# A change to a kernel

A Trainium2 kernel in Tile for eight cores. Each change is traced through the code before it is run; then its result is given, and at the end why.

## The inputs

From the reference program:

~~~python
kernel_name = 'mk_conv_preact_d2_conv_nchw128_cc8285'
~~~

The reference program's inputs, by name, type and shape, before any split over the cores:

~~~text
x: bfloat16 [8, 128, 128, 128]
L0_conv_f: bfloat16 [12]
L1_conv_a1: bfloat16 [1, 128, 64, 2]
L1_conv_b1: bfloat16 [64, 128, 32, 2]
L1_conv_c1: bfloat16 [32, 64, 32, 2]
L1_conv_d1: bfloat16 [32, 64, 1, 2]
L1_conv_a2: bfloat16 [1, 128, 64, 2]
L1_conv_b2: bfloat16 [64, 128, 32, 2]
L1_conv_c2: bfloat16 [32, 64, 32, 2]
L1_conv_d2: bfloat16 [32, 64, 1, 2]
~~~

## The kernel

This version passes the check below.

~~~python
from contextlib import ExitStack
import ml_dtypes
import numpy as np
import concourse.bass as bass
from concourse import mybir
from concourse.kernels.custom_comms.mesh import tile_mesh_alltoall_device
from concourse.libnrt import CoreAddress, get_dma_mask_from_physical, logical_to_physical_core_id
BF = mybir.dt.bfloat16
F32 = mybir.dt.float32
AF = mybir.ActivationFunctionType
ALU = mybir.AluOpType
AX = mybir.AxisListType
GROUPS = [list(range(8))]
WIN = (0, 118, 138)
QWIN = (0, 4, 9, 13)
OCOL = ((0, 59, 0), (59, 118, 0), (118, 128, 49))
def input_shard_spec():
    q = ("core_b", "hbm")
    return {
        "x": (("core_a", "core_b", "hbm"), None, None, None),
        "L1_conv_c1": (None, q, None, None),
        "L1_conv_c2": (None, q, None, None),
    }
def _slot_kx():
    kx = np.zeros(128)
    for s in range(8):
        for t in range(16):
            kx[s * 16 + t] = 16 * s + t if s < 4 else -(16 * (7 - s) + t + 1)
    return kx
def _consts():
    n = np.arange(128)
    w = 2 * np.pi / 128
    parts = {}
    parts["flip"] = np.eye(128)[::-1]
    parts["ident"] = np.eye(128)
    kk = np.arange(65)
    parts["fh"] = np.concatenate([np.cos(w * np.outer(n, kk)), -np.sin(w * np.outer(n, kk[1:64]))], 1)
    ky = np.arange(64)
    c, s = np.cos(w * np.outer(n, ky)), np.sin(w * np.outer(n, ky))
    hv = (slice(0, 32), slice(32, 64))
    parts["mr"] = np.concatenate([m for z in hv for m in (c[:, z], -s[:, z], c[:, z], -s[:, z])], 1)
    parts["mi"] = np.concatenate([m for z in hv for m in (s[:, z], c[:, z], -s[:, z], -c[:, z])], 1)
    kx = _slot_kx()
    hp = n.reshape(4, 4, 8).transpose(1, 0, 2).reshape(-1)
    parts["fc"] = np.cos(w * np.outer(kx, hp))
    parts["fs"] = np.sin(w * np.outer(kx, hp))
    al = np.where(ky == 0, 1.0, 2.0)[:, None] / 16384
    rc, rs = al * np.cos(w * np.outer(ky, n)), -al * np.sin(w * np.outer(ky, n))
    parts["rw"] = np.concatenate([rc, rs], 0)
    parts["g4"] = (n[:, None] // 4 == n[None, :] // 4).astype(float)
    off, o = {}, 0
    for k in parts:
        off[k] = (o, o + parts[k].shape[1])
        o += parts[k].shape[1]
    return np.concatenate(list(parts.values()), 1).astype(ml_dtypes.bfloat16), off
class Evac:
    def __init__(self, nc):
        self.nc, self.a, self.v = nc, 0.0, 0.0
    def pick(self, n):
        ca, cv = 0.833 * n + 60, 1.04 * n + 75
        if self.a + ca <= self.v + cv:
            self.a += ca
            return True
        self.v += cv
        return False
    def copy(self, out, in_, n, scale=None):
        nc = self.nc
        if self.pick(n):
            nc.scalar.activation(out, in_, AF.Copy, scale=1.0 if scale is None else scale)
        elif scale is None:
            nc.vector.tensor_copy(out, in_)
        else:
            nc.vector.tensor_scalar(out, in_, scale, None, op0=ALU.mult)
    def pair(self, moves):
        nc = self.nc
        ca, cv = (sum(r * n + k for _, _, n in moves) for r, k in ((0.833, 60), (1.04, 75)))
        act = self.a + ca <= self.v + cv
        if act:
            self.a += ca
        else:
            self.v += cv
        for out, in_, _ in moves:
            if act:
                nc.scalar.activation(out, in_, AF.Copy)
            else:
                nc.vector.tensor_copy(out, in_)
    def relu(self, out, in_, n, scale):
        nc = self.nc
        if self.pick(n):
            nc.scalar.activation(out, in_, AF.Relu, scale=scale)
        else:
            nc.vector.tensor_scalar(out, in_, 0.0, scale, op0=ALU.max, op1=ALU.mult)
def kernel(tc, ins, outs):
    eng = mybir.EngineType
    with tc.manual_schedule(engines={eng.PE, eng.Activation, eng.DVE, eng.Pool, eng.SP}):
        _body(tc, ins, outs[0])
def _in_turn(items):
    for _, unit in sorted(items, key=lambda it: it[0]):
        unit()
def _body(tc, ins, out):
    nc = tc.nc
    xin = ins["x"]
    c1n, off1 = _consts()
    zeros = nc.inline_tensor(np.zeros((2, 256), ml_dtypes.bfloat16), name="zeros")
    pad = nc.dram_tensor("padded_taps", [520], BF)
    ctab1 = nc.inline_tensor(c1n, name="ctab1")
    x1d = nc.dram_tensor("x1_scratch", [128, 128, 128], BF)
    ev = Evac(nc)
    mm = nc.tensor.matmul
    with ExitStack() as top:
        kp = top.enter_context(tc.sbuf_pool(name="keep", bufs=1))
        big_a = kp.tile([128, 16384], BF, name="big_a")
        big_b = kp.tile([128, 16384], BF, name="big_b")
        big_e = kp.tile([128, 16384], BF, name="big_e")
        cst1 = kp.tile([128, c1n.shape[1]], BF, name="cst1")
        C = {k: cst1[:, a:b] for k, (a, b) in off1.items()}
        ones = kp.tile([128, 1], BF, name="ones")
        ones32 = kp.tile([128, 128], F32, name="ones32")
        epst = kp.tile([128, 1], F32, name="epst")
        gt = kp.tile([128, 2, 16, 64], BF, name="gt")
        bt = kp.tile([128, 16, 2, 128], BF, name="bt")
        ma_r = kp.tile([128, 256], BF, name="ma_r")
        ma_i = kp.tile([128, 256], BF, name="ma_i")
        q2 = kp.tile([128, 128], F32, name="q2")
        r2 = kp.tile([128, 1], F32, name="r2")
        m2 = kp.tile([128, 1], F32, name="m2")
        xv = big_a[:].rearrange("p (c w) -> p c w", c=128)
        a1v = big_b[:].rearrange("p (k c) -> p k c", k=128)
        def wgen(pp, tag, ch, q):
            y0 = 8 * ch
            wc = (big_e if ch % 2 == 0 else big_a)[:].rearrange("p (f r i) -> p f r i", f=128, r=2)
            pss = [pp.tile([128, 2, 256], F32, name="pw", tag=tag, bufs=6) for _ in range(2)]
            for e in range(2):
                for hf in range(2):
                    sl = slice(64 * hf, 64 * hf + 64)
                    mm(pss[hf][:, e, :], bt[sl, q, e, :], gt[sl, :, :, y0 : y0 + 8], start=True, stop=True)
            for hf in range(2):
                i0 = 4 * q + 2 * hf
                ev.copy(wc[:, :, :, i0 : i0 + 2], pss[hf][:].rearrange("p e (r f) -> p f r e", r=2), 512)
        with tc.sbuf_pool(name="pa", bufs=2) as pa, tc.psum_pool(name="pps", bufs=2) as pp:
            ue = pa.tile([128, 394], BF, name="ue", bufs=1)
            uf = pa.tile([128, 266], BF, name="uf", bufs=1)
            tf = pa.tile([128, 118], BF, name="tf", bufs=1)
            def row(q, n0, n, src):
                q.dma_start(out=bass.AP(pad, n0, [[1, n]]), in_=src)
            row(nc.scalar, 254, 12, bass.AP(ins["L0_conv_f"][:].tensor, 0, [[1, 12]]))
            row(nc.scalar, 0, 254, zeros[0, :254])
            row(nc.gpsimd, 266, 254, zeros[1, :254])
            def load_x(g, q):
                q.dma_start(out=xv[:, 8 * g : 8 * g + 8, :], in_=xin[0, 8 * g : 8 * g + 8].rearrange("c h w -> h c w"))
            load_x(0, nc.sync)
            nc.scalar.preload_act_table(AF.Sqrt)
            nc.scalar.dma_start(out=cst1[:], in_=ctab1[:, :])
            load_x(1, nc.sync)
            nc.sync.dma_start(out=uf[:], in_=bass.AP(pad, 0, [[2, 128], [1, 266]]))
            nc.sync.dma_start(out=tf[:], in_=bass.AP(pad, 138, [[1, 128], [1, 118]]))
            for g in range(2, 4):
                load_x(g, nc.sync)
            pid = nc.partition_id()
            for g in range(4, 16):
                load_x(g, nc.sync)
            a_nat = pa.tile([128, 64, 2], BF, name="a_nat", bufs=1)
            b_nat = pa.tile([128, 64, 32, 2], BF, name="b_nat", bufs=1)
            c_nat = pa.tile([32, 16, 32, 2], BF, name="c_nat", bufs=1)
            d_nat = pa.tile([64, 64, 2], BF, name="d_nat", bufs=1)
            def load_w(n, rev):
                nc.sync.dma_start(out=a_nat[:], in_=ins[f"L1_conv_a{n}"][0])
                csrc = ins[f"L1_conv_c{n}"][:]
                if rev:
                    csrc = bass.AP(csrc.tensor, 15 * 64, [[1024, 32], [-64, 16], [2, 32], [1, 2]])
                nc.sync.dma_start(out=c_nat[:], in_=csrc)
                for h in range(2):
                    nc.sync.dma_start(
                        out=d_nat[32 * h : 32 * h + 32], in_=ins[f"L1_conv_d{n}"][:].rearrange("k y u r -> k y (u r)")
                    )
                nc.sync.dma_start(out=b_nat[:], in_=ins[f"L1_conv_b{n}"][:].rearrange("i c j r -> c i j r"))
            with tc.If(pid < 4) as cmp:
                load_w(1, False)
            with cmp.Else():
                load_w(2, True)
            tw = pa.tile([128, 99], BF, name="tw", bufs=1)
            el = pa.tile([128, 128], BF, name="el", bufs=1)
            nc.vector.memset(ones[:], 1.0)
            nc.vector.memset(ones32[:], 1.0)
            nc.vector.memset(epst[:], 1e-5)
            mean = pa.tile([128, 32], F32, name="mean", bufs=1)
            rstd = pa.tile([128, 32], F32, name="rstd", bufs=1)
            def square(g, tag, act=False):
                sq = pa.tile([128, 8, 128], BF, name=tag, bufs=3 if tag == "sq" else 2)
                xg = xv[:, 8 * g : 8 * g + 8, :]
                if act:
                    ev.a += 905
                    nc.scalar.activation(sq[:], xg, AF.Square)
                else:
                    nc.gpsimd.tensor_tensor(sq[:], xg, xg, op=ALU.mult)
                return sq
            sums = pa.tile([128, 2, 128], F32, name="sums", bufs=1)
            def gn1_sums(g, sq):
                ps = pp.tile([128, 512], F32, name="pst", tag="po")
                for j in range(8):
                    mm(ps[:, j : j + 1], xv[:, 8 * g + j, :], ones[:], start=True, stop=True)
                for j in range(8):
                    mm(ps[:, 8 + j : 9 + j], sq[:, j, :], ones[:], start=True, stop=True)
                nc.vector.tensor_copy(
                    sums[:, :, 8 * g : 8 * g + 8], ps[:, :16].rearrange("p (s c) -> p s c", s=2)
                )
            def gn1_steps(g0, n):
                ng, k0 = 2 * n, 2 * g0
                mv, rv = mean[:, k0 : k0 + ng], rstd[:, k0 : k0 + ng]
                t = {}
                def a():
                    pt = pp.tile([128, 2, 8 * n], F32, name="ps_tot", tag="po")
                    mm(pt[:], ones32[:], sums[:, :, 8 * g0 : 8 * (g0 + n)], start=True, stop=True)
                    t["g"] = pa.tile([128, 2, ng], F32, name="gsum")
                    nc.vector.tensor_reduce(
                        t["g"][:], pt[:].rearrange("p s (g k) -> p s g k", k=4), axis=AX.X, op=ALU.add
                    )
                def b():
                    nc.vector.tensor_scalar(mv, t["g"][:, 0, :], 1.0 / 65536, None, op0=ALU.mult)
                def c():
                    t["m"] = pa.tile([128, ng], F32, name="msq")
                    nc.vector.tensor_tensor(t["m"][:], mv, mv, op=ALU.mult)
                def d():
                    t["v"] = pa.tile([128, ng], F32, name="var")
                    nc.vector.scalar_tensor_tensor(
                        t["v"][:], t["g"][:, 1, :], 1.0 / 65536, t["m"][:], op0=ALU.mult, op1=ALU.subtract
                    )
                def e():
                    nc.vector.tensor_scalar(t["v"][:], t["v"][:], 0.0, None, op0=ALU.max)
                def f():
                    nc.scalar.activation(t["v"][:], t["v"][:], AF.Sqrt, bias=epst[:])
                def h():
                    nc.vector.reciprocal(rv, t["v"][:])
                return [a, b, c, d, e, f, h]
            xns = {}
            def center(g, engine):
                xn = xns[g] = pa.tile([128, 8, 128], BF, name="xn")
                if engine is nc.vector:
                    for j in range(2):
                        sl, k = slice(4 * j, 4 * j + 4), 2 * g + j
                        engine.tensor_scalar(
                            xn[:, sl, :],
                            xv[:, 8 * g + 4 * j : 8 * g + 4 * j + 4, :],
                            mean[:, k : k + 1],
                            None,
                            op0=ALU.subtract,
                        )
                    return
                engine.tensor_tensor(
                    xn[:].rearrange("p (a b) w -> p a (b w)", a=2),
                    xv[:, 8 * g : 8 * g + 8, :].rearrange("p (a b) w -> p a (b w)", a=2),
                    mean[:, 2 * g : 2 * g + 2].unsqueeze(2).to_broadcast([128, 2, 512]),
                    op=ALU.subtract,
                )
            sq0 = square(0, "sq", act=True)
            gn1_sums(0, sq0)
            sqs = [square(1, "sq", act=True)]
            uw = pa.tile([128, 3, 128], BF, name="uw", bufs=1)
            pu = pp.tile([128, 512], F32, name="pu", tag="pm", bufs=6)
            pv = pp.tile([128, 512], F32, name="pv", tag="pm", bufs=6)
            for u in range(3):
                mm(pu[:, 128 * u : 128 * u + 128], uf[:, WIN[u] : WIN[u] + 128], C["flip"], start=True, stop=True)
            mm(pv[:, :59], C["flip"], tf[:, 0:118:2], start=True, stop=True)
            for q in range(4):
                c0 = 2 + 32 * q
                mm(pv[:, 59 + 10 * q : 69 + 10 * q], C["flip"], tf[:, c0 : c0 + 20 : 2], start=True, stop=True)
            mm(pv[:, 128:394], C["flip"], uf[:], start=True, stop=True)
            steps = gn1_steps(0, 1)
            steps[0]()
            steps[1]()
            center(0, nc.vector)
            nc.scalar.activation(uw[:].rearrange("p u h -> p (u h)"), pu[:, :384], AF.Copy)
            nc.vector.tensor_copy(tw[:], pv[:, :99])
            pe = pp.tile([128, 512], F32, name="pe", tag="pm", bufs=6)
            for u, (o0, o1, t0) in enumerate(OCOL):
                mm(pe[:, o0:o1], uw[:, u, :], tw[:, t0 : t0 + o1 - o0], start=True, stop=True)
            nc.vector.tensor_copy(ue[:, :266], pv[:, 128:394])
            nc.vector.tensor_scalar(ue[:, 266:394], pe[:, :128], 2.0, None, op0=ALU.mult)
            nc.scalar.activation(el[:], pe[:, :128], AF.Copy, scale=0.02)
            for step in steps[2:]:
                step()
            sqs += [square(g, "sq", act=True) for g in (2, 3)]
            def weight_units():
                units = []
                wt = {}
                def prep():
                    md = wt["md"] = pa.tile([64, 2, 64], BF, name="md", bufs=1)
                    nc.gpsimd.tensor_copy(md[0:32, 0, :], d_nat[0:32, :, 0])
                    nc.gpsimd.tensor_copy(md[0:32, 1, :], d_nat[0:32, :, 1])
                    nc.gpsimd.tensor_copy(md[32:64, 0, :], d_nat[32:64, :, 1])
                    nc.gpsimd.tensor_scalar(md[32:64, 1, :], d_nat[32:64, :, 0], -1.0, None, op0=ALU.mult)
                    sg = wt["sg"] = pa.tile([128, 2], F32, name="sg", bufs=1)
                    nc.gpsimd.memset(sg[:], -1.0)
                    nc.gpsimd.memset(sg[0:32, 0:1], 1.0)
                    sg2 = wt["sg2"] = pa.tile([128, 1], F32, name="sg2", bufs=1)
                    nc.gpsimd.memset(sg2[:], -1.0)
                    nc.gpsimd.memset(sg2[0:64, :], 1.0)
                    cp = wt["cp"] = pa.tile([32, 16, 2, 32], BF, name="cp", bufs=1)
                    nc.gpsimd.tensor_copy(cp[:], c_nat[:].rearrange("j t k r -> j t r k"))
                    ap = wt["ap"] = pa.tile([128, 2, 64], BF, name="ap", bufs=1)
                    nc.gpsimd.tensor_copy(ap[:], a_nat[:].rearrange("o i r -> o r i"))
                    wt["bp"] = pa.tile([128, 16, 2, 2, 64], BF, name="bp", bufs=1)
                    wt["st"] = pa.tile([64, 16, 2, 2, 32], BF, name="st", bufs=1)
                units.append(prep)
                def bperm(h, e, r):
                    def f():
                        nc.gpsimd.tensor_copy(
                            wt["bp"][:, :, e, h, 32 * r : 32 * r + 32],
                            b_nat[:].rearrange("c (q z) j r -> c q z j r", z=4)[:, :, 2 * h + e, :, r],
                        )
                    return f
                units += [bperm(h, e, r) for h in range(2) for e in range(2) for r in range(2)]
                def s_unit(rj, t0):
                    def f():
                        i32 = C["ident"][0:32, 0:32]
                        cp, st = wt["cp"], wt["st"]
                        ps = pp.tile([128, 512], F32, name="ps_s", tag="pm", bufs=6)
                        psv = ps[:64, :256].rearrange("p (t j) -> p t j", t=8)
                        for t in range(8):
                            if rj == 0:
                                mm(psv[:, t, :], cp[:, t0 + t].rearrange("j r k -> j (r k)"), i32, start=True, stop=True)
                            else:
                                mm(psv[0:32, t, :], cp[:, t0 + t, 1, :], i32, start=True, stop=True)
                                mm(psv[32:64, t, :], cp[:, t0 + t, 0, :], i32, start=True, stop=True)
                        ev.copy(
                            st[:, t0 : t0 + 8, :, rj, :],
                            psv.unsqueeze(2).to_broadcast([64, 8, 2, 32]),
                            512,
                            scale=wt["sg"][:64, rj : rj + 1],
                        )
                    return f
                units += [s_unit(rj, t0) for rj in range(2) for t0 in (0, 8)]
                def g_unit(q):
                    def f():
                        ps = pp.tile([128, 512], F32, name="ps_g", tag="pm", bufs=6)
                        for t in range(4):
                            mm(
                                ps[:, 128 * t : 128 * t + 128],
                                wt["st"][:, 4 * q + t].rearrange("p a b j -> p (a b j)"),
                                wt["md"][:].rearrange("p r y -> p (r y)"),
                                start=True,
                                stop=True,
                            )
                        ev.copy(
                            gt[:, :, 4 * q : 4 * q + 4, :].rearrange("p r t y -> p t r y"),
                            ps[:].rearrange("p (t r y) -> p t r y", t=4, r=2),
                            512,
                        )
                    return f
                units += [g_unit(q) for q in range(4)]
                def b_unit(q):
                    def f():
                        ps = pp.tile([128, 512], F32, name="ps_b", tag="pm", bufs=6)
                        for n in range(4):
                            mm(
                                ps[:, 128 * n : 128 * n + 128],
                                wt["bp"][:, q + n // 2, n % 2].rearrange("c h f -> c (h f)"),
                                C["ident"],
                                start=True,
                                stop=True,
                            )
                        ev.copy(bt[:, q : q + 2].rearrange("p a b c -> p (a b c)"), ps[:], 512)
                    return f
                units += [b_unit(q) for q in range(0, 16, 2)]
                def a_unit():
                    ap, sg2 = wt["ap"], wt["sg2"]
                    ps = pp.tile([128, 512], F32, name="ps_a", tag="pm", bufs=6)
                    mm(ps[:, 0:128], ap[:].rearrange("o r i -> o (r i)"), C["ident"], start=True, stop=True)
                    mm(ps[0:64, 128:256], ap[:, 1, :], C["ident"], start=True, stop=True)
                    mm(ps[64:128, 128:256], ap[:, 0, :], C["ident"], start=True, stop=True)
                    ev.copy(ma_r[:, 0:128], ps[:, 0:128], 128, scale=sg2[:])
                    ev.copy(ma_r[:, 128:256], ps[:, 128:256], 128)
                    ev.copy(ma_i[:, 0:128], ps[:, 128:256], 128, scale=-1.0)
                    ev.copy(ma_i[:, 128:256], ps[:, 0:128], 128, scale=sg2[:])
                units.append(a_unit)
                return units
            at, alt, zt, bst, b3t = {}, {}, {}, {}, {}
            def s1(g, j):
                if j == 0:
                    at[g] = pa.tile([128, 8 * 266], BF, name="a")
                    alt[g] = pa.tile([128, 8, 128], BF, name="al", bufs=3)
                ps = pp.tile([128, 394], F32, name="p1", tag="pm", bufs=6)
                mm(ps[:], xns[g][:, j, :], ue[:], start=True, stop=True)
                ev.pair([(at[g][:, 266 * j : 266 * j + 266], ps[:, :266], 266), (alt[g][:, j, :], ps[:, 266:394], 128)])
            def s2(g, i):
                if i == 0:
                    zt[g] = pa.tile([128, 18, 266], BF, name="z")
                    bst[g] = pa.tile([128, 2, 1064], BF, name="bs")
                s = min(118 * i, 2000)
                ps = pp.tile([128, 266], F32, name="py", tag="pm", bufs=6)
                mm(ps[:], at[g][:, s : s + 128], ue[:, :266], start=True, stop=True)
                ev.relu(zt[g][:, i, :], ps[:], 266, 3.96)
            def s3(g, blk, u):
                nb = 354 if blk < 2 else 351
                ps = pp.tile([128, 354], F32, name="pb", tag="pm", bufs=6)
                for k in range(6):
                    i = 6 * blk + k
                    n, t0 = (59, 0) if i < 17 else (56, 3)
                    mm(
                        ps[:, 59 * k : 59 * k + n],
                        zt[g][:, i, WIN[u] : WIN[u] + 128],
                        tw[:, t0 : t0 + n],
                        start=True,
                        stop=True,
                    )
                ev.copy(bst[g][:, u, 354 * blk : 354 * blk + nb], ps[:, :nb], nb)
            def s3r(g):
                b3 = b3t[g] = pa.tile([128, 295], BF, name="b3")
                ps = pp.tile([128, 295], F32, name="pr", tag="pm", bufs=6)
                for k in range(5):
                    for q in range(4):
                        i = QWIN[q] + k
                        n, t0 = (59, 0) if i < 17 else (56, 3)
                        mm(
                            ps[32 * q : 32 * q + 32, 59 * k : 59 * k + n],
                            zt[g][:, i, 234:266],
                            tw[:, t0 : t0 + n],
                            start=True,
                            stop=True,
                        )
                ev.copy(b3[:, :292], ps[:, :292], 292)
            po = {}
            def s4(g, k):
                if k % 4 == 0:
                    po[g] = pp.tile([128, 4, 128], F32, name="po4", tag="po")
                ps = po[g]
                i = k % 4
                mm(ps[:, i, :], alt[g][:, k, :], el[:], start=True, stop=False)
                for u, (o0, o1, t0) in enumerate(OCOL[:2]):
                    mm(
                        ps[:, i, o0:o1],
                        bst[g][:, u, 133 * k : 133 * k + 128],
                        tw[:, t0 : t0 + o1 - o0],
                        start=False,
                        stop=False,
                    )
                q = k // 2
                f0 = 133 * k - 59 * QWIN[q]
                mm(
                    ps[:, i, 118:128],
                    b3t[g][:, f0 : f0 + 128],
                    tw[:, 59 + 10 * q : 69 + 10 * q],
                    start=False,
                    stop=True,
                )
                if i == 3:
                    xs = xv[:, 8 * g + k - 3 : 8 * g + k + 1, :]
                    n = 2 * g + k // 4
                    nc.vector.scalar_tensor_tensor(xs, ps[:], rstd[:, n : n + 1], xs, op0=ALU.mult, op1=ALU.add)
                    ev.v += 607
            def f1(g, j):
                c0 = 8 * g + j
                ps = pp.tile([128, 4, 128], F32, name="pf1", tag="po")
                for i in range(4):
                    mm(ps[:, i, :], xv[:, c0 + i, :], C["fh"], start=True, stop=True)
                ev.copy(a1v[:, :, c0 : c0 + 4], ps[:].rearrange("p c k -> p k c"), 512)
            sq2 = {}
            def post(g):
                nc.sync.dma_start(
                    out=x1d[8 * g : 8 * g + 8].rearrange("c h w -> h c w"), in_=xv[:, 8 * g : 8 * g + 8, :]
                )
                sq2[g] = square(g, "sq2")
            def q2sum(g):
                ps = pp.tile([128, 512], F32, name="pq", tag="po")
                for j in range(8):
                    mm(ps[:, j : j + 1], sq2[g][:, j, :], ones[:], start=True, stop=True)
                nc.vector.tensor_copy(q2[:, 8 * g : 8 * g + 8], ps[:, :8])
                ev.v += 120
            def warm(n):
                pd = pp.tile([128, 512], F32, name="pd", tag="po")
                for _ in range(n):
                    mm(pd[:], C["ident"], cst1[:, :512], start=True, stop=True)
            wu = weight_units()
            gsq = {}
            for tick in range(19):
                it = []
                def put(pos, f, *a):
                    it.append((pos, lambda: f(*a)))
                g = tick
                if g < 16:
                    for j in range(8):
                        put((j + 0.5) / 8, s1, g, j)
                if tick == 0:
                    for k in (1, 2, 3):
                        put(0.1 + 0.1 * k, gn1_sums, k, sqs[k - 1])
                for t0, n, g0, p0, dp in ((0, 3, 1, 0.5, 0.05), (2, 4, 4, 0.31, 0.06), (7, 8, 8, 0.05, 0.1)):
                    if tick == t0:
                        for k, step in enumerate(gn1_steps(g0, n)):
                            put(p0 + dp * k, step)
                if g + 1 < 16:
                    put(0.6 if tick == 0 else 0.52, center, g + 1, nc.gpsimd)
                for pair, t0 in ((4, 0), (6, 1), (8, 2), (10, 3), (12, 4), (14, 5)):
                    for k in range(2):
                        if tick == t0:
                            pos = (0.01, 0.95)[k] if tick == 0 else 0.01 + 0.5 * k
                            act = k == 1 and tick > 0
                            put(pos, lambda g=pair + k, act=act: gsq.__setitem__(g, square(g, "sq", act=act)))
                        if tick == t0 + 1:
                            put(0.08 + 0.13 * k, lambda g=pair + k: gn1_sums(g, gsq[g]))
                g = tick - 1
                if 0 <= g < 16:
                    for i in range(18):
                        put((i + 0.5) / 18, s2, g, i)
                    for u in range(2):
                        put(0.44 + 0.1 * u, s3, g, 0, u)
                        put(0.78 + 0.1 * u, s3, g, 1, u)
                g = tick - 2
                if 0 <= g < 16:
                    for u in range(2):
                        put(0.11 + 0.08 * u, s3, g, 2, u)
                    put(0.07, s3r, g)
                    for k in range(4):
                        put(0.25 + 0.04 * k, s4, g, k)
                        put(0.47 + 0.04 * k, s4, g, 4 + k)
                    put(0.66, f1, g, 0)
                    put(0.87, f1, g, 4)
                    put(0.91, post, g)
                g = tick - 3
                if 0 <= g < 16:
                    put(0.2, q2sum, g)
                if tick == 18:
                    put(0.19, warm, 2)
                if tick >= 17:
                    for k in range(8 if tick == 17 else 4):
                        q = k if tick == 17 else 8 + k
                        put((k + 0.3) / 8, wgen, pp, "pm", 0, q)
                if 5 <= tick < 14 and wu:
                    for k in range(3):
                        if wu:
                            put(0.3 + 0.3 * k, wu.pop(0))
                _in_turn(it)
            pq = pp.tile([128, 512], F32, name="pq2", tag="po")
            mm(pq[:, 0:1], a1v[:, 0, :], ones[:], start=True, stop=True)
            mm(pq[:, 1:2], q2[:], ones32[:, 0:1], start=True, stop=True)
            s2t = pa.tile([128, 2], F32, name="s2t", bufs=1)
            nc.vector.tensor_copy(s2t[:], pq[:, :2])
            ev.v += 1500
            wgen(pp, "pm", 0, 12)
            g4 = pa.tile([128, 128], F32, name="g4", bufs=1)
            nc.vector.tensor_copy(g4[:], C["g4"])
            pt = pp.tile([128, 512], F32, name="pt2", tag="po")
            warm(1)
            mm(pt[:, :2], g4[:], s2t[:], start=True, stop=True)
            wgen(pp, "pm", 0, 13)
            warm(5)
            mv2 = pa.tile([128, 2], F32, name="mv2", bufs=1)
            nc.vector.tensor_scalar(mv2[:], pt[:, :2], 1.0 / 65536, None, op0=ALU.mult)
            v2 = pa.tile([128, 1], F32, name="v2", bufs=1)
            nc.vector.tensor_tensor(v2[:], mv2[:, 0:1], mv2[:, 0:1], op=ALU.mult)
            nc.vector.tensor_tensor(v2[:], mv2[:, 1:2], v2[:], op=ALU.subtract)
            nc.vector.tensor_scalar(v2[:], v2[:], 0.0, None, op0=ALU.max)
            nc.scalar.activation(v2[:], v2[:], AF.Sqrt, bias=epst[:])
            nc.vector.reciprocal(r2[:], v2[:])
            nc.vector.tensor_scalar(m2[:], mv2[:, 0:1], -16384.0, None, op0=ALU.mult)
        pb = top.enter_context(tc.sbuf_pool(name="pb", bufs=2, reuse_waits="tile"))
        big_c = pb.tile([128, 16384], BF, name="big_c", bufs=1)
        big_d = pb.tile([128, 16384], BF, name="big_d", bufs=1)
        xf = big_c[:].rearrange("p (z l f) -> p z l f", z=2, l=128)
        with tc.psum_pool(name="pbp", bufs=2, reuse_waits="tile") as pp:
            def f2(z, i):
                ks = [0] if i < 0 else list(range(4 * i + 1, 4 * i + 5))
                ps = pp.tile([128, 4, 128], F32, name="pf2", tag="pw", bufs=6)
                cols = slice(128 * z, 128 * z + 128)
                for j, k in enumerate(ks):
                    edge = k in (0, 64)
                    mm(ps[:, j, :], a1v[:, k, :], C["mr"][:, cols], start=True, stop=edge)
                    if not edge:
                        mm(ps[:, j, :], a1v[:, 64 + k, :], C["mi"][:, cols], start=False, stop=True)
                if i < 0:
                    nc.vector.tensor_scalar(xf[:, z, 0, :], ps[:, 0, 0:64], r2[:], None, op0=ALU.mult)
                    if z == 0:
                        nc.vector.tensor_scalar(
                            xf[:, 0, 0, 0:1], ps[:, 0, 0:1], m2[:], r2[:], op0=ALU.add, op1=ALU.mult
                        )
                    return
                k0 = 4 * i + 1
                l0 = (7 - (4 * i) // 16) * 16 + (4 * i) % 16
                if i < 15:
                    pos = xf[:, z, k0 : k0 + 4, :]
                    both = bass.AP(pos.tensor, pos.offset, [pos.ap[0], [64 * (l0 - k0), 2], *pos.ap[1:]])
                    ev.copy(both, ps[:].rearrange("p k (s f) -> p s k f", s=2), 512, scale=r2[:])
                else:
                    nc.vector.tensor_scalar(xf[:, z, k0 : k0 + 3, :], ps[:, :3, 0:64], r2[:], None, op0=ALU.mult)
                    nc.vector.tensor_scalar(xf[:, z, l0 : l0 + 4, :], ps[:, :, 64:128], r2[:], None, op0=ALU.mult)
            for z in range(2):
                for i in range(-1, 16):
                    f2(z, i)
                    if z == 0 and i in (2, 6):
                        wgen(pp, "pw", 0, 14 + (i == 6))
                    if z == 1 and i % 2:
                        wgen(pp, "pw", 1, (i + 1) // 2)
                half = slice(8192 * z, 8192 * z + 8192)
                tile_mesh_alltoall_device(
                    tc,
                    big_d[:, half].rearrange("p (s f) -> p s f", s=8),
                    big_c[:, half].rearrange("p (s f) -> p s f", s=8),
                    replica_groups=GROUPS,
                )
            xr = big_d[:].rearrange("p (z b t r y) -> p z t y r b", z=2, b=8, t=16, r=2)
            osend = big_b[:].rearrange("p (h o r y) -> p h o r y", h=8, o=128, r=2)
            pts = {}
            def mix(ch, y2):
                wc = (big_e if ch % 2 == 0 else big_a)[:].rearrange("p (f m) -> p f m", f=128)
                if y2 == 0:
                    pts[ch] = pb.tile([128, 8, 2, 8, 16], BF, name="pt", bufs=3)
                ps = pp.tile([128, 512], F32, name="pmx", tag="px" if ch < 7 else "pw", bufs=2 if ch < 7 else 6)
                for n in range(32):
                    t, y = n // 2, 2 * y2 + n % 2
                    mm(
                        ps[:, 16 * n : 16 * n + 16],
                        wc[:, t * 8 + y],
                        xr[:, ch // 4, t, 8 * (ch % 4) + y],
                        start=True,
                        stop=True,
                    )
                ev.copy(
                    pts[ch][:, 2 * y2 : 2 * y2 + 2].rearrange("p y r b t -> p y (r b) t"),
                    ps[:].rearrange("p (t y m) -> p y m t", t=16, y=2),
                    512,
                )
            def astage(ch, y2):
                ps = pp.tile([128, 2, 256], F32, name="pa2", tag="px" if ch < 7 else "pw", bufs=2 if ch < 7 else 6)
                for e in range(2):
                    for ri, ma in ((0, ma_r), (1, ma_i)):
                        mm(
                            ps[:, e, :],
                            pts[ch][:, 2 * y2 + e, ri].rearrange("p b t -> p (b t)"),
                            ma[:],
                            start=ri == 0,
                            stop=ri == 1,
                        )
                ev.copy(osend[:, ch, :, :, 2 * y2 : 2 * y2 + 2], ps[:].rearrange("p e (r o) -> p o r e", r=2), 512)
            def exchange(ch, cuts=(0, 2048)):
                src = big_b[:, 2048 * ch : 2048 * ch + 2048]
                dst = big_b[:, 2048 * ((ch - 1) % 8) :][:, :2048]
                parts = [slice(a, b) for a, b in zip(cuts, cuts[1:])]
                with tc.collective(replica_groups=GROUPS, shared_outs=[dst], sems=len(parts)) as cc:
                    incs = [
                        cc.remote_dma_broadcast_einops(
                            dst[:, sl],
                            src[:, sl],
                            remote_sem=sem,
                            rearrange="R (S p) f -> S (R p) f",
                            sizes={"p": 16},
                        )
                        for sl, sem in zip(parts, cc.sems)
                    ]
                    for sl, sem, inc in zip(parts, cc.sems, incs):
                        cc.wait_inc(sem, inc, acquire=[dst[:, sl]])
                return dst.rearrange("p (o r y) -> p o r y", o=128, r=2)
            orv = big_c[:].rearrange("p (o f) -> p o f", o=128)
            ory = big_c[:].rearrange("p (o r y) -> p o r y", o=128, r=2)
            sx0 = bt[:].rearrange("p a b c -> p (a b c)").rearrange("p (o f) -> p o f", o=32)
            sx0y = bt[:].rearrange("p a b c -> p (a b c)").rearrange("p (o r y) -> p o r y", o=32, r=2)
            for ch in range(8):
                it = []
                for y2 in range(4):
                    it.append(((y2 + 0.4) / 4, lambda y2=y2: mix(ch, y2)))
                    if y2 < 3:
                        it.append(((y2 + 1.5) / 4, lambda y2=y2: astage(ch, y2)))
                if ch > 0:
                    it.append((0.05, lambda: astage(ch - 1, 3)))
                if ch < 7:
                    qs = range(16) if ch else range(9, 16)
                    for n, q in enumerate(qs):
                        it.append(((n + 0.5) / len(qs), lambda q=q: wgen(pp, "pw", ch + 1, q)))
                _in_turn(it)
                if ch == 7:
                    tail = [(6, exchange(6))]
                    astage(7, 3)
                    tail.append((7, exchange(7, (0, 512, 2048))))
                    for n, part in tail:
                        ys = slice(8 * n, 8 * n + 8)
                        nc.vector.tensor_copy(ory[:, :32, :, ys], part[:, :32])
                        nc.scalar.activation(sx0y[:, :, 0, ys], part[:, :32, 1], AF.Copy, scale=-1.0)
                        nc.scalar.activation(sx0y[:, :, 1, ys], part[:, :32, 0], AF.Copy)
                        nc.gpsimd.tensor_copy(ory[:, 64:, :, ys], part[:, 64:])
                    for n, part in tail:
                        nc.vector.tensor_copy(ory[:, 32:64, :, 8 * n : 8 * n + 8], part[:, 32:64])
                elif ch:
                    part = exchange(ch - 1)
                    nc.gpsimd.tensor_copy(ory[:, :, :, 8 * ch - 8 : 8 * ch], part)
                if ch == 6:
                    nc.gpsimd.tensor_scalar(sx0y[:, :, 0, :48], ory[:, :32, 1, :48], -1.0, None, op0=ALU.mult)
                    nc.gpsimd.tensor_copy(sx0y[:, :, 1, :48], ory[:, :32, 0, :48])
                if ch in (3, 6):
                    dst = big_d if ch == 3 else big_e
                    for e in range(2):
                        q = 2 * (ch == 6) + e
                        for hq in range(4):
                            nc.sync.dma_start(
                                out=dst[32 * hq : 32 * hq + 32, 4096 * e : 4096 * e + 4096],
                                in_=x1d[32 * q : 32 * q + 32, 32 * hq : 32 * hq + 32, :].rearrange("o h w -> o (h w)"),
                            )
        xres = [t[:, :8192].rearrange("p (q h w) -> p q h w", q=2, h=32) for t in (big_d, big_e)]
        with tc.psum_pool(name="pcp", bufs=2, reuse_waits="tile") as pp:
            ress = {}
            warm = pp.tile([128, 256], F32, name="warm", bufs=1)
            for _ in range(24):
                mm(warm[:], C["ident"], cst1[:, :256], start=True, stop=True)
            pieces = [(0, 0, 1), (0, 1, 1), (0, 2, 2)] + [(q, z, 2) for q in (1, 2, 3) for z in (0, 2)]
            def piece(p):
                q, z, nz = pieces[p]
                base = 8192 * (q % 2)
                v = big_a[:, base : base + 4096].rearrange("p (z h o) -> p z h o", z=4, h=32)
                sx = sx0 if q == 0 else big_a[:, base + 4096 : base + 8192].rearrange("p (o f) -> p o f", o=32)
                oq = orv[:, 32 * q : 32 * q + 32, :]
                n = 32 * nz
                hs = slice(32 * z, 32 * z + n)
                no = 512 // n
                for o0 in range(0, 32, no):
                    if z == 0 and q:
                        os = slice(o0, o0 + no)
                        nc.vector.tensor_scalar(sx[:, os, 0:64], oq[:, os, 64:128], -1.0, None, op0=ALU.mult)
                        nc.vector.tensor_copy(sx[:, os, 64:128], oq[:, os, 0:64])
                    ps = pp.tile([128, no, n], F32, name="pk", bufs=4)
                    for j in range(no):
                        mm(ps[:, j, :], oq[:, o0 + j, :], C["fc"][:, hs], start=True, stop=False)
                        mm(ps[:, j, :], sx[:, o0 + j, :], C["fs"][:, hs], start=False, stop=True)
                    ev.copy(
                        v[:, z : z + nz, :, o0 : o0 + no].rearrange("p z h o -> p (z h) o"),
                        ps[:].rearrange("p o h -> p h o"),
                        512,
                    )
                res = ress[p] = pb.tile([128, 8 * nz, 128], BF, name="res", tag="pt", bufs=3)
                for s in range(2 * nz):
                    ps = pp.tile([128, 4, 128], F32, name="pz", bufs=3)
                    h = 8 * z + 4 * s
                    act = s % 2 == 1
                    if act:
                        mm(ps[:], C["ident"], xres[q // 2][:, q % 2, h : h + 4, :], start=True, stop=False)
                    for j in range(4):
                        for hq in range(4):
                            mm(
                                ps[32 * hq : 32 * hq + 32, j, :],
                                v[:, (h + j) // 8, 8 * hq + (h + j) % 8, :],
                                C["rw"],
                                start=not act,
                                stop=not act or j == 3,
                            )
                    dst = res[:, 4 * s : 4 * s + 4, :]
                    if act:
                        nc.scalar.activation(dst, ps[:], AF.Copy)
                    else:
                        nc.vector.tensor_tensor(dst, ps[:], xres[q // 2][:, q % 2, h : h + 4, :], op=ALU.add)
            def own(p):
                store(p, 0, ress[p][:].rearrange("p h w -> p (h w)"))
            def store(p, b, src):
                q, z, nz = pieces[p]
                dst = out[b, 32 * q : 32 * q + 32].rearrange("o (a h) w -> a o (h w)", a=4)
                nc.sync.dma_start(out=dst[:, :, 1024 * z : 1024 * (z + nz)], in_=src)
            def buffers(p):
                f = 1024 * pieces[p][2]
                if p < 2:
                    near, far = big_e[:, 8192 + 3072 * p :], big_d[:, 8192 + 4096 * p :]
                elif p % 2 == 0:
                    near, far = big_b[:, :8192], big_b[:, 8192:]
                else:
                    near, far = big_e[:, 8192:], big_d[:, 8192:]
                near, far = near[:, : 3 * f], far[:, : 4 * f]
                def slot(b):
                    return near[:, (b - 1) * f : b * f] if b < 4 else far[:, (b - 4) * f : (b - 3) * f]
                return near, far, slot
            sems = {}
            def gather(ps, stream):
                slots = [buffers(p) for p in ps]
                outs = [t for near, far, _ in slots for t in (near, far)]
                with tc.collective(replica_groups=GROUPS, shared_outs=outs, sems=len(outs), stream=stream) as cc:
                    for n, p in enumerate(ps):
                        sems[p] = cc, cc.sems[2 * n], cc.sems[2 * n + 1]
                    for arm in tc.SwitchCoreId([mybir.EngineType.Pool], n=128):
                        rank = arm.logical % 8
                        if not rank:
                            cc.wait_entry_barrier(synchronizes=outs)
                            continue
                        d = logical_to_physical_core_id(arm.logical - rank, arm.node_id_4)
                        ca = CoreAddress.from_physical(d)
                        for p, (_, _, slot) in zip(ps, slots):
                            cc.remote_dma(
                                slot(rank),
                                ress[p][:].rearrange("p h w -> p (h w)"),
                                remote_sem=sems[p][1 + rank // 4],
                                pid=ca.pnc,
                                routing_id=ca.rid,
                                dma_engine_mask=get_dma_mask_from_physical(arm.pa.phys, d),
                            )
            def finish(p, mine=()):
                near, far, slot = buffers(p)
                cc, snear, sfar = sems[p]
                cc.wait_inc(snear, 48, acquire=[near])
                for b in range(1, 4):
                    store(p, b, slot(b))
                for m in mine:
                    own(m)
                cc.wait_inc(sfar, 32, acquire=[far])
                for b in range(4, 8):
                    store(p, b, slot(b))
            for p in range(3):
                piece(p)
            with tc.If(pid == 0):
                own(0)
            gather((0, 1, 2), 0)
            piece(3)
            with tc.If(pid == 0):
                finish(0, (1,))
                finish(1)
                own(2)
            for p in range(3, len(pieces)):
                gather((p,), p % 2)
                if p + 1 < len(pieces):
                    piece(p + 1)
                last = p + 1 == len(pieces)
                with tc.If(pid == 0):
                    finish(p - 1)
                    if not last:
                        own(p)
            with tc.If(pid == 0):
                finish(p, (p,))
~~~

## The check

Each version is built for the chip and then run in the instruction-level simulator with its race detector on. The run must end, and the outputs must be finite and agree with the reference within bounds. A version can fail by a data race, a semaphore race, a deadlock, NaN or inf, wrong values, a read of memory that it has not written, or a refusal by the build. The simulator fills memory that was never written with NaN and refuses most reads of bytes that still belong to an earlier tile. Tile gives a tile its slot at its first write; tiles of one tag take their slots in the order in which the code first writes them, while other ready work may be reordered; a deadlock over slots is found when the kernel is built. The race detector takes semaphore waits and drains, with what follows from them, as order. Queue order serves between TensorE's matmuls and transposes, except in the row-tile case below; on another engine it does not order a compute instruction's write after an earlier compute instruction's read, whatever the distance. It also counts as data races, when nothing orders them, two engines on one PSUM bank and 32-partition quadrant, reads included; two matmuls from different row tiles of one tiling mode into one bank and quadrant; and two Pool instructions in which different Q7 cores both read or both write the same 16 partitions, the cores being counted from each operand's start partition. A wait on an engine's compute instruction covers its earlier compute instructions. Most reads of SBUF or PSUM bytes last written under another tensor's name are refused, padding included.

## Change 1, to the kernel above

~~~diff
--- before.py
+++ after.py
@@ -252,29 +252,34 @@
                     mean[:, 2 * g : 2 * g + 2].unsqueeze(2).to_broadcast([128, 2, 512]),
                     op=ALU.subtract,
                 )
+            def warm(n):
+                pd = pp.tile([128, 512], F32, name="pd", tag="po")
+                for _ in range(n):
+                    mm(pd[:], C["ident"], cst1[:, :512], start=True, stop=True)
             sq0 = square(0, "sq", act=True)
             gn1_sums(0, sq0)
             sqs = [square(1, "sq", act=True)]
+            steps = gn1_steps(0, 1)
+            steps[0]()
+            steps[1]()
+            center(0, nc.vector)
+            warm(3)
             uw = pa.tile([128, 3, 128], BF, name="uw", bufs=1)
             pu = pp.tile([128, 512], F32, name="pu", tag="pm", bufs=6)
             pv = pp.tile([128, 512], F32, name="pv", tag="pm", bufs=6)
-            for u in range(3):
-                mm(pu[:, 128 * u : 128 * u + 128], uf[:, WIN[u] : WIN[u] + 128], C["flip"], start=True, stop=True)
             mm(pv[:, :59], C["flip"], tf[:, 0:118:2], start=True, stop=True)
             for q in range(4):
                 c0 = 2 + 32 * q
                 mm(pv[:, 59 + 10 * q : 69 + 10 * q], C["flip"], tf[:, c0 : c0 + 20 : 2], start=True, stop=True)
             mm(pv[:, 128:394], C["flip"], uf[:], start=True, stop=True)
-            steps = gn1_steps(0, 1)
-            steps[0]()
-            steps[1]()
-            center(0, nc.vector)
+            for u in range(3):
+                mm(pu[:, 128 * u : 128 * u + 128], uf[:, WIN[u] : WIN[u] + 128], C["flip"], start=True, stop=True)
+            nc.vector.tensor_copy(tw[:], pv[:, :99])
+            nc.vector.tensor_copy(ue[:, :266], pv[:, 128:394])
             nc.scalar.activation(uw[:].rearrange("p u h -> p (u h)"), pu[:, :384], AF.Copy)
-            nc.vector.tensor_copy(tw[:], pv[:, :99])
             pe = pp.tile([128, 512], F32, name="pe", tag="pm", bufs=6)
             for u, (o0, o1, t0) in enumerate(OCOL):
                 mm(pe[:, o0:o1], uw[:, u, :], tw[:, t0 : t0 + o1 - o0], start=True, stop=True)
-            nc.vector.tensor_copy(ue[:, :266], pv[:, 128:394])
             nc.vector.tensor_scalar(ue[:, 266:394], pe[:, :128], 2.0, None, op0=ALU.mult)
             nc.scalar.activation(el[:], pe[:, :128], AF.Copy, scale=0.02)
             for step in steps[2:]:
@@ -466,10 +471,6 @@
                     mm(ps[:, j : j + 1], sq2[g][:, j, :], ones[:], start=True, stop=True)
                 nc.vector.tensor_copy(q2[:, 8 * g : 8 * g + 8], ps[:, :8])
                 ev.v += 120
-            def warm(n):
-                pd = pp.tile([128, 512], F32, name="pd", tag="po")
-                for _ in range(n):
-                    mm(pd[:], C["ident"], cst1[:, :512], start=True, stop=True)
             wu = weight_units()
             gsq = {}
             for tick in range(19):
@@ -488,7 +489,7 @@
                         for k, step in enumerate(gn1_steps(g0, n)):
                             put(p0 + dp * k, step)
                 if g + 1 < 16:
-                    put(0.6 if tick == 0 else 0.52, center, g + 1, nc.gpsimd)
+                    put({0: 0.6, 7: 0.52}.get(tick, 0.005), center, g + 1, nc.gpsimd)
                 for pair, t0 in ((4, 0), (6, 1), (8, 2), (10, 3), (12, 4), (14, 5)):
                     for k in range(2):
                         if tick == t0:
@@ -520,6 +521,9 @@
                     put(0.2, q2sum, g)
                 if tick == 18:
                     put(0.19, warm, 2)
+                if tick < 2:
+                    for k in range(4 - 2 * tick):
+                        put(0.2 + 0.2 * k, warm, 1)
                 if tick >= 17:
                     for k in range(8 if tick == 17 else 4):
                         q = k if tick == 17 else 8 + k
~~~

### Trace

1. Hunks, in order.
- `warm(n)` is defined earlier: PSUM tag `po`, one [128,512] F32 tile `pd`, reads `cst1`.
- `steps[0]`, `steps[1]` and `center(0, nc.vector)` move ahead of the flip matmuls, followed by `warm(3)`.
- The `pu` matmuls go after the `pv` ones (tag `pm`); the `tw` and `ue[:, :266]` copies go before the `uw` copy.
- The old `warm` definition is removed.
- `center(g + 1, nc.gpsimd)` moves to position 0.005 except at ticks 0 and 7 (tag `xn`, tile `mean`).
- `warm(1)` is added four times in tick 0 and twice in tick 1.

2. Is everything `warm` names in place? The call follows the definition. `pp` is then the first PSUM pool, and the later `warm = pp.tile(...)` in `_body` comes after all calls. `cst1` is 128+128+128+256+256+128+128+128+128 = 1408 columns, so `[:, :512]` fits. `ctab1` fills it by `nc.scalar.dma_start(out=cst1[:], in_=ctab1[:, :])` earlier. Operands are bf16 in SBUF, and the output of 512 fp32 is one bank, the limit the Trainium skill gives for one matmul. Legal.

3. Can `po` with two slots stall? The order of first writes is: `pst` of group 0, `ps_tot`, `pd`. `pd` needs the `pst` slot, freed by `nc.vector.tensor_copy(sums...)`, which DVE issues before the reduce of `ps_tot`. Neither waits for `pd`. The next `po` tile, in tick 0, can take the `ps_tot` slot after `tensor_reduce`, or that of `pd`, whose only accessors are its matmuls. Nothing circular.

4. Tick 0 `po` users: `gn1_sums` at 0.2, 0.3, 0.4; `warm` at 0.2, 0.4, 0.6, 0.8; `ps_tot` at 0.5. Each unit writes and finishes reading its tile inside itself. Tick 1: sums at 0.08 and 0.21, warms at 0.2 and 0.4. At tick 2 `4 - 2 * tick` is not reached because of `if tick < 2`. The long-lived `po4`, held across four `s4` calls, first appears at tick 2, so no warm falls inside it. Repeated writes to `pd` are all TensorE with full-height operands, hence one row tile and queue order; `start=True` overwrites each time. A bank passing from a DVE reader to `pd` goes through the slot release. No bank conflict.

5. Does the setup reorder read anything early? `mm(pv...)` needs `tf`, `uf` and `C["flip"]`, all from earlier DMAs. `tw` reads `pv[:, :99]`: 59 + 4*10 = 99 columns written. `ue[:, :266]` reads `pv[:, 128:394]`, written by the whole-`uf` matmul. `uw` reads `pu[:, :384]`, three blocks of 128. `pe` follows both `uw` and `tw`. `pu`, `pv` and `pe` take three of six `pm` slots, in separate banks, so ACT on `pu` beside DVE on `pv` does not collide. The other half of `ue` still comes from `pe`. Values are the same.

6. `center(0)` still follows `steps[1]`, which writes `mean[:, 0:2]`. `steps[2:]` still run before tick 0, so `rstd` is unaffected.

7. Does the earlier Pool `center` read `mean` unwritten? Tick 0: `center(1)` at 0.6, mean step at 0.55, columns 2:8 written. Tick 1 at 0.005: `center(2)` reads 4:6, written. Tick 2: `center(3)` reads 6:8, written. Tick 3: `center(4)` reads 8:10; `gn1_steps(4, 4)` wrote 8:16 at tick 2, position 0.37. Tick 6: `center(7)` reads 14:16, written. Tick 7 is the hazard: `center(8)` reads 16:18, written at 0.05 + 0.1 = 0.15. The dictionary keeps 0.52 there, so it is safe. Ticks 8 to 14 read up to 32, written in tick 7.

8. Does `xn` with two slots hold? At tick g, `center(g+1)` wants the slot of `xns[g-1]`, whose last reader is `s1(g-1, 7)` at 0.9375 of tick g-1. It has already been issued, and `xns[g]` keeps the other slot. Tick 1 replaces `xns[0]`; tick 8 replaces `xns[7]`; tick 14 replaces `xns[13]`. Pool waits only for earlier PE work.

9. Does Pool order close a cycle with `sq`? Tick 0's `square(4)` at 0.01 waits for `gn1_sums(1)` at 0.2, as does the unchanged `center(1)` behind it; that sum uses ACT's square and no Pool result. Before it on PE stand `s1(0, ...)` units fed by DVE's `center(0)`. At tick 1 `square(6)` takes the slot of `sq` 3, last read in tick 0; `center(2)` ahead of it waits only on `s1(0, 7)`. No cycle.

10. Pool neighbours: `center` and `square` operands all start at partition 0, so each core keeps its own 16 partitions. `center(g+1)` reads raw `xv` group g+1, whereas `s4` rewrites group g-2. Disjoint.

11. The riskiest new access is the early `mean` read, closed by `{0: 0.6, 7: 0.52}`. `po` pressure is closed by `tick < 2`. No fault was found; the forecast is a pass.

Verdict before the run: it passes the check (chance of passing: 95 in 100).

### Result

The version passed the check.

## Why change 1 passed

A near version read memory that it had not written, or went out of bounds:

~~~text
concourse.bass_interp.WorkerFailure: Worker process crashed during simulation: 1 (exit code 1), 2 (exit code 1), 3 (exit code 1), 4 (exit code 1), 5 (exit code 1), 6 (exit code 1), 7 (exit code 1), 8 (exit code 1)
Worker 1 raised RuntimeError: Attempt to read data for sbuf tensor mean_172 (id: 29) accessed memory that's uninitialized
(The other workers' errors are in this exception's `raised`, and on stderr.)
~~~

From that version to this one:

~~~diff
--- before.py
+++ after.py
@@ -253,4 +253,8 @@
                     op=ALU.subtract,
                 )
+            def warm(n):
+                pd = pp.tile([128, 512], F32, name="pd", tag="po")
+                for _ in range(n):
+                    mm(pd[:], C["ident"], cst1[:, :512], start=True, stop=True)
             sq0 = square(0, "sq", act=True)
             gn1_sums(0, sq0)
@@ -260,4 +264,5 @@
             steps[1]()
             center(0, nc.vector)
+            warm(3)
             uw = pa.tile([128, 3, 128], BF, name="uw", bufs=1)
             pu = pp.tile([128, 512], F32, name="pu", tag="pm", bufs=6)
@@ -467,8 +472,4 @@
                 nc.vector.tensor_copy(q2[:, 8 * g : 8 * g + 8], ps[:, :8])
                 ev.v += 120
-            def warm(n):
-                pd = pp.tile([128, 512], F32, name="pd", tag="po")
-                for _ in range(n):
-                    mm(pd[:], C["ident"], cst1[:, :512], start=True, stop=True)
             wu = weight_units()
             gsq = {}
@@ -489,5 +490,5 @@
                             put(p0 + dp * k, step)
                 if g + 1 < 16:
-                    put(0.6 if tick == 0 else 0.005, center, g + 1, nc.gpsimd)
+                    put({0: 0.6, 7: 0.52}.get(tick, 0.005), center, g + 1, nc.gpsimd)
                 for pair, t0 in ((4, 0), (6, 1), (8, 2), (10, 3), (12, 4), (14, 5)):
                     for k in range(2):
@@ -521,4 +522,7 @@
                 if tick == 18:
                     put(0.19, warm, 2)
+                if tick < 2:
+                    for k in range(4 - 2 * tick):
+                        put(0.2 + 0.2 * k, warm, 1)
                 if tick >= 17:
                     for k in range(8 if tick == 17 else 4):
~~~

The place easiest to break is the Pool `center` that fills `xn` for the next group. At tick g it is called for group g + 1 and reads that group's two columns of `mean`, so `center(8)` at tick 7 needs columns 16:18. Those are written only by `gn1_steps(8, 8)`, from the entry `(7, 8, 8, 0.05, 0.1)`: the reduce sits at 0.05 and the `mean` write at 0.15 of that same tick.

`_in_turn` issues units by position. The line `put({0: 0.6, 7: 0.52}.get(tick, 0.005), ...)` keeps tick 7 at 0.52, after 0.15, and tick 0 at 0.6, after the write at 0.55. For every other tick the columns were written in an earlier tick, so 0.005 is late enough.

The near version had `0.6 if tick == 0 else 0.005`. At tick 7 its read of `mean` was issued before its producer, so no earlier write existed for Tile to order it after. The message says a read of `mean_172` met uninitialized memory. It does not name the instruction, but the `put` line of `center` is the only differing line that touches `mean`, and tick 7 is the only tick at which 0.005 comes before the write, so it is `center(8)`.

The deciding rule comes from the code's issue order together with the check's refusal of unwritten memory. The added `warm` calls write only their own `pd` tile, all before the first `po4` at tick 2.

On a chip. No chip run of this version is shown, and a pass in the simulator leaves that open.

The trace in hindsight. The forecast was right. Step 7 decided it: it walked the `mean` columns tick by tick and named `center(8)` at tick 7 as the hazard, closed by 0.52 against 0.15, which the near version's run bears out.

Two steps overstate. Step 8, "Pool waits only for earlier PE work": `center` also reads `mean`, written by DVE, and `xv`, loaded by DMA. Step 9, "waits only on `s1(0, 7)`": `center(2)` also needs `mean` columns 4:6 from DVE. Those columns are written in tick 0, at 0.55, so neither slip opens a cycle. The other counts recompute, among them 1408 columns, 99 columns of `pv` and the `sq` slots.

The result settles for the simulator the `po` and Pool doubts of steps 3, 4, 8 and 9.

To carry over. When a unit is moved earlier within each round of a scheduled loop, list for every round which columns it reads and where they are written, and look for a round whose producer runs in that same round. Here only ticks 0 and 7 were such rounds.
